# A change to a kernel

A Trainium2 kernel in raw Bass for eight cores. Each change is traced through the code before it is run; then its result is given, and at the end why.

## The inputs

From the reference program:

~~~python
kernel_name = 'mk_conv_seq_d1_conv_nhwc64_785c9d'
~~~

The reference program's inputs, by name, type and shape, before any split over the cores:

~~~text
x: float32 [2, 256, 64, 64]
L0_conv_spiral_eye: float32 [4096, 4096]
L0_conv_despiral_eye: float32 [4096, 4096]
L0_conv_despiral_r_eye: float32 [4096, 4096]
L0_conv_ln_gamma: float32 [256]
L0_conv_ln_beta: float32 [256]
L0_conv_m1_in_proj: float32 [256, 1024]
L0_conv_m1_conv_w: float32 [512, 4]
L0_conv_m1_conv_b: float32 [512]
L0_conv_m1_x_proj: float32 [512, 48]
L0_conv_m1_dt_w: float32 [16, 512]
L0_conv_m1_dt_b: float32 [512]
L0_conv_m1_A_log: float32 [512, 16]
L0_conv_m1_D: float32 [512]
L0_conv_m1_out_proj: float32 [512, 256]
L0_conv_m2_in_proj: float32 [256, 1024]
L0_conv_m2_conv_w: float32 [512, 4]
L0_conv_m2_conv_b: float32 [512]
L0_conv_m2_x_proj: float32 [512, 48]
L0_conv_m2_dt_w: float32 [16, 512]
L0_conv_m2_dt_b: float32 [512]
L0_conv_m2_A_log: float32 [512, 16]
L0_conv_m2_D: float32 [512]
L0_conv_m2_out_proj: float32 [512, 256]
L0_conv_conv_w: float32 [256, 512]
L0_conv_conv_b: float32 [256]
~~~

## The kernel

This version passes the check below. Parts that the changes do not touch are left out, as marked.

~~~python
from contextlib import ExitStack
import concourse.bass as bass
from concourse import mybir
F32 = mybir.dt.float32
BF16 = mybir.dt.bfloat16
I32 = mybir.dt.int32
ALU = mybir.AluOpType
ACT = mybir.ActivationFunctionType
CORES = 8
P = 128
BATCH, DIM, L = 2, 256, 4096
DIRS = 2
SHARES = CORES // BATCH
LO = L // SHARES
DIN, DS, DTR, TAPS = 512, 16, 16, 4
T = 512
NCH = L // T
KD = DIM // P
KI = DIN // P
# ... lines 20 to 22 left out
UNITS = DIRS * NCH
# ... lines 24 to 28 left out
W = 2 * DS
LAG = 2
RING = 5
BC_RING = 4
EYE_RING = 4
X_RING = 4
STEPS = {0: [("x2", 2)], 1: [("x3", 2)], 3: [("t0", -1), ("t1", -1), ("t2", -1), ("t3", -1)], 4: [("c0", 2)],
         5: [("c1", 2)], 6: [("d0", 1), ("d1", 1)], 7: [("d2", 1), ("d3", 1)], 8: [("c2", 2)], 9: [("c3", 2)],
# ... lines 37 to 56 stand in the diff
class Carve:
    def __init__(self, arena):
        self.arena, self.at = arena, 0
    def take(self, n):
        a = self.arena[:, self.at:self.at + n]
        self.at += n
        assert self.at <= self.arena.shape[1]
        return a
class Early:
    TILES = 3
    def __init__(self, arena, sem):
# ... lines 68 to 70 left out
        folds = Carve(arena[:, self.folds_at:words - L])
        self.op_t = [folds.take(KD * DIN).rearrange("p (k n) -> p k n", k=KD) for _ in range(DIRS)]
        self.cw_t = [folds.take(KD * DIM).rearrange("p (k n) -> p k n", k=KD) for _ in range(DIRS)]
        self.eyes_at = self.folds_at - self.TILES * L
# ... lines 75 to 87 stand in the diff
        return Carve(arena[:, self.free_at:self.eyes_at])
    def load_x_weights(self, queue, t, d):
        queue.dma_start(self.w_in[:, :, 0:DIN], t["in_proj"][d][:, :, 0:DIN]).then_inc(self.w_x_ld, 16)
# ... lines 91 to 100 stand in the diff
            return ctx.enter_context(nc.semaphore(name))
        def psum(name, shape):
            return ctx.enter_context(nc.psum_tensor(name, shape, F32))
        y_ps = psum("y_ps", [P, KI, T])
        da_ps = psum("da_ps", [P, 2, T])
        g_ps = psum("g_ps", [P, 2, T])
        words = 52 * 1024 - 512
# ... lines 108 to 120 stand in the diff
    iota = early.iota
    eye = c.take(EYE_RING * L).rearrange("p (i n) -> p i n", i=EYE_RING)
    copied = c.take(L // 2).bitcast(BF16)
    marked = early.eye[:, early.TILES - 1]
    mark, total, good, clipped = c.take(NT), c.take(NT), c.take(NT), c.take(NT)
    count, ones, eps = c.take(1), c.take(1), c.take(1)
    ident, rev, gb = early.ident, c.take(P), c.take(2 * KD)
# ... lines 128 to 134 left out
    iota_ld, const_ld = sem("iota_ld"), sem("const_ld")
    eye_ld = [sem(f"eye_ld{i}") for i in range(EYE_RING)]
    x_got = [sem(f"x_got{i}") for i in range(X_RING)]
    mark_done, total_done, zeroed, link_done, counted = (
        sem("mark_done"), sem("total_done"), sem("zeroed"), sem("link_done"), sem("counted"))
    clip_done, row_ready, stat_done, mv_done = sem("clip_done"), sem("row_ready"), sem("stat_done"), sem("mv_done")
    ln_done, rstd_done, xn_done = sem("ln_done"), sem("rstd_done"), sem("xn_done")
    tr_done, tr_used, xt_out = sem("tr_done"), sem("tr_used"), [sem("xt_out0"), sem("xt_out1")]
    STATS, NORM, TAKE = 2, 3, 4
    with nc.Block() as block:
        @block.sync
        def _(sp):
            sp.dma_start(iota, t["iota"].to_broadcast([P, L])).then_inc(iota_ld, 16)
            for i in range(NT):
# ... lines 149 to 151 left out
                sp.dma_start(eye[:, i % EYE_RING], t["eyes"][i]).then_inc(eye_ld[i % EYE_RING], 16)
                if i == EYE_RING:
# ... lines 154 to 167 stand in the diff
        @block.vector
        def _(dve):
            def find(i):
# ... lines 171 to 173 left out
                nc.vector.scalar_tensor_tensor(marked, eye[:, i % EYE_RING], 0.0, iota, ALU.not_equal,
                                               ALU.mult, accum_out=mark[:, i:i + 1]).then_inc(mark_done, 1)
# ... lines 176 to 189 left out
            def normalise(i):
                dve.wait_ge(rstd_done, i + 1)
                dve.wait_ge(mv_done, i + 1)
                if i >= 2:
# ... lines 194 to 200 stand in the diff
            nc.vector.memset(total, 0.0).then_inc(zeroed, 1)
            dve.wait_ge(zeroed, 4)
# ... lines 203 to 225 left out
        def _(act):
# ... lines 227 to 269 left out
        def _(pe):
# ... lines 271 to 284 left out
        def _(pool):
# ... lines 286 to 292 left out
def dense_prologue(nc, t, arena, early, y_ps, g_ps, xt_scr, perm, sem):
    c = early.free(arena)
    ident, rev, gb, eps = c.take(P), c.take(P), c.take(2 * KD), c.take(1)
# ... lines 296 to 303 left out
    const_ld, x_ld, s_ld = sem("dense_const_ld"), sem("dense_x_ld"), [sem("s_ld0"), sem("s_ld1")]
# ... lines 305 to 308 left out
    with nc.Block() as block:
        @block.sync
        def _(sp):
# ... lines 312 to 331 left out
        def _(pe):
# ... lines 333 to 358 left out
        def _(dve):
            gathered = dve.value_load(perm[0:1, 0:1], min_val=0, max_val=1)
            with dve.If(gathered == 0):
                nc.vector.memset(eps, EPS).then_inc(eps_set, 1)
                for i in range(NT):
                    dve.wait_ge(acc_done, i + 1)
                    nc.vector.bn_stats(stats[:, i % 2], y_ps[:, i % 2, 0:DIM]).then_inc(stat_done, 1)
# ... lines 366 to 371 left out
                    nc.vector.tensor_scalar(xn[:, i % 2], y_ps[:, i % 2, 0:DIM], mv[:, i % 2, 0:1],
                                            rstd[:, i % 2:i % 2 + 1], ALU.subtract, ALU.mult).then_inc(xn_done, 1)
        @block.scalar
        def _(act):
# ... lines 376 to 386 left out
            with act.If(gathered == 0):
# ... lines 388 to 390 left out
                for i in range(NT):
# ... lines 392 to 394 left out
                    nc.scalar.activation(rstd[:, i % 2:i % 2 + 1], lnv[:, i % 2:i % 2 + 1], ACT.Exp,
                                         scale=-0.5).then_inc(rstd_done, 1)
# ... lines 397 to 404 stand in the diff
    conv_w = [a[:, 0:KI * TAPS].rearrange("p (k a) -> p k a", k=KI) for a in small]
    conv_b = [a[:, KI * TAPS:KI * (TAPS + 1)] for a in small]
    dt_b = [a[:, KI * (TAPS + 1):KI * (TAPS + 2)] for a in small]
    d_skip = [a[:, KI * (TAPS + 2):KI * (TAPS + 3)] for a in small]
# ... lines 409 to 412 left out
    skip_diag = [c.take(KI * P).rearrange("p (k n) -> p k n", k=KI) for _ in range(DIRS)]
    w_out = [c.take(KI * DIM).rearrange("p (k n) -> p k n", k=KI) for _ in range(DIRS)]
    x_in = [c.take(KD * T).rearrange("p (k n) -> p k n", k=KD) for _ in range(2)]
    x_pre = c.take(KI * (T + PAD)).rearrange("p (k n) -> p k n", k=KI)
    xs = [c.take(KI * T).rearrange("p (k n) -> p k n", k=KI) for _ in range(2)]
    zs = [c.take(KI * T).rearrange("p (k n) -> p k n", k=KI)]
    dt_x = c.take(KI * T).rearrange("p (k n) -> p k n", k=KI)
    y_tok = dt_x
# ... lines 421 to 428 stand in the diff
    mark_half = c.take(2 * DIRS * NTO).rearrange("p (h i) -> p h i", h=2)
    count, ones = c.take(1), c.take(1)
    marked = u[0].rearrange("p k n -> p (k n)")
    copied = delta[1].rearrange("p k n -> p (k n)").bitcast(BF16)
    late = Carve(arena[:, early.eyes_at:])
    u.append(late.take(KI * T).rearrange("p (k n) -> p k n", k=KI))
    hb = [late.take(KI * T).rearrange("p (k n) -> p k n", k=KI) for _ in range(RING)]
    assert early.eyes_at + late.at == early.folds_at
    b_bc = [late.take(T) for _ in range(BC_RING)]
    c_bc = [late.take(T) for _ in range(BC_RING)]
    zs.append(late.take(KI * T).rearrange("p (k n) -> p k n", k=KI))
    yg = late.take(KI * T).rearrange("p (k n) -> p k n", k=KI)
    small_ld, fold_ld, eye_ld = early.small_ld, early.fold_ld, early.eye_ld
    cleared, diag_ready, a_exped, a_ready = sem("cleared"), sem("diag_ready"), sem("a_exped"), sem("a_ready")
    x_ld = [sem("xin_ld0"), sem("xin_ld1")]
# ... lines 444 to 465 stand in the diff
            for b in range(2):
                sp.dma_start(x_in[b], xt_scr[b].rearrange("p (k n) -> p k n", k=KD)).then_inc(x_ld[b], 16)
            for i in range(TILES - 1, DIRS * NTO):
                if i >= TILES:
# ... lines 470 to 494 stand in the diff
                at = INDEX[kind, n, s]
                bank = g_ps[:, at % 2]
                if at >= 2:
                    pe.wait_ge(taken, at - 1)
                if kind == "w":
# ... lines 500 to 510 stand in the diff
                        pe.wait_ge(x_ld[n % 2], 16 * (n // 2 + 1))
                        if n % NCH == 0:
                            pe.wait_ge(early.w_x_ld, 16 * (n // NCH + 1))
                    if kind == "z0":
                        pe.wait_ge(early.w_z_ld, 16 * (n // NCH + 1))
# ... lines 516 to 519 left out
                elif kind[0] == "c":
                    j = int(kind[1])
                    if kind == "c0":
                        pe.wait_ge(diag_ready, n // NCH + 1)
                    for a in range(TAPS):
                        m = nc.tensor.matmul(bank, conv_diag[:, j, a], x_pre[:, j, a:a + T],
                                             start=(a == 0), stop=(a == TAPS - 1))
                elif kind == "proj":
# ... lines 528 to 539 stand in the diff
                    if j == 0:
                        pe.wait_ge(y_out, TC * (n + 1))
                    for q in range(TC):
                        m = nc.tensor.transpose(bank[:, q * P:(q + 1) * P], y_tok[:, q, j * P:(j + 1) * P], ident)
                else:
                    i = int(kind[1])
                    if i == 0:
                        pe.wait_ge(gated, KI * (n + 1))
                    for q in range(2):
                        for k in range(KI):
                            tok = (2 * i + q) * P
                            m = nc.tensor.matmul(bank[:, q * DIM:(q + 1) * DIM], yg[:, k, tok:tok + P],
# ... lines 552 to 561 stand in the diff
                                         skip_group_check=True)
                if k == KI - 1:
                    m.then_inc(summed, 1)
            def skips(n):
                if n == 0:
                    pe.wait_ge(cleared, 1)
                    pe.wait_ge(perm_set, 1)
                for q in range(TC):
                    if n:
                        pe.wait_ge(y_out, TC * (n - 1) + q + 1)
# ... lines 572 to 578 stand in the diff
            pe.wait_ge(link_done, 5)
            nc.tensor.matmul(y_ps[0:1, 0, 0:1], ones, count, start=True, stop=True).then_inc(counted, 1)
            for n in range(UNITS):
                for s in range(DS):
# ... lines 583 to 597 left out
        def _(act):
# ... lines 599 to 610 stand in the diff
                    act.wait_ge(carried, n - n // NCH)
                if kind == "c0" and n >= 2:
                    act.wait_ge(u_ready, n - 1)
                if kind[0] == "z" and n >= 2:
                    act.wait_ge(gated, KI * (n - 2) + int(kind[1]) + 1)
                if kind == "d0" and n:
# ... lines 617 to 629 stand in the diff
                    j = int(kind[1])
                    if kind == "c3" and (n + 1) % NCH:
                        nc.scalar.activation(x_pre[:, :, 0:PAD], x_pre[:, :, T:T + PAD], ACT.Copy).then_inc(carried, 1)
                    m = nc.scalar.activation(xs[n % 2][:, j], bank, ACT.Identity, bias=conv_b[n // NCH][:, j:j + 1])
# ... lines 634 to 640 stand in the diff
                elif kind[0] == "t":
                    m = nc.scalar.activation(yg[:, int(kind[1])], bank, ACT.Copy)
                else:
# ... lines 644 to 656 stand in the diff
            def silu_x(n):
                act.wait_ge(taken, took("c3", n))
                nc.scalar.activation(xs[n % 2], xs[n % 2], ACT.Silu).then_inc(silu_x_done, 1)
            def silu_z(n):
                act.wait_ge(taken, took("z3", n))
                nc.scalar.activation(zs[n % 2], zs[n % 2], ACT.Silu).then_inc(silu_z_done, 1)
            def softplus(i, n):
                of = i % 2
                blocks = slice(of * (KI // 2), (of + 1) * (KI // 2))
                half = delta[n % 2][:, blocks]
                if i < 2:
                    act.wait_ge(taken, took(("d1", "d3")[i], n))
                if i >= 2:
                    act.wait_ge(soft, SOFTS * n + i - 1)
                if i < 2:
                    nc.scalar.activation(half, dt_x[:, blocks], ACT.Relu, scale=-1.0, bias=clip).then_inc(soft, 1)
# ... lines 673 to 676 left out
            act.wait_ge(small_ld, 16 * DIRS)
            for d in range(DIRS):
                nc.scalar.activation(a_exp[d], a_log[d], ACT.Exp).then_inc(a_exped, 1)
            act.wait_ge(cleared, 1)
            def row_sums(i):
# ... lines 682 to 684 left out
                nc.scalar.activation(copied, eye[:, i % TILES], ACT.Copy,
                                     accum_out=total[:, i:i + 1]).then_inc(total_done, 1)
            tiles = list(range(DIRS * NTO))
            for at, p in enumerate(FOLDED + FIRST_FRONT):
# ... lines 689 to 703 stand in the diff
            while tiles:
# ... lines 705 to 708 left out
            for n in range(UNITS):
                act.wait_ge(delta_ready, n + 1)
                front = n + 1 < UNITS
                for s in range(DS):
                    todo = step_products(n, s)
# ... lines 714 to 774 stand in the diff
                pool.wait_ge(res_out, 16 * NCH)
                pool.wait_ge(bu_ready, UNITS * DS)
                for i in range(NTO):
                    pool.indirect_dma_start(u[1].rearrange("p k n -> p (k n)")[:, i * DIM:(i + 1) * DIM], None, tok_scr[0:L],
                                            bass.IndirectOffsetOnAxis(ap=rows[:, NT + i:NT + i + 1], axis=0)
# ... lines 780 to 813 stand in the diff
            nc.vector.memset(total, 0.0)
            nc.vector.memset(x_pre[:, :, 0:PAD], 0.0)
            for d in range(DIRS):
                nc.vector.memset(state[d], 0.0)
# ... lines 818 to 825 stand in the diff
                nc.vector.tensor_scalar(a_neg[d].rearrange("p k s -> p (k s)"), a_exp[d], -1.0, None,
                                        ALU.mult).then_inc(a_ready, 1)
            dve.wait_ge(cleared, 1)
            def find(i):
                for half in range(2):
# ... lines 831 to 835 left out
                    nc.vector.scalar_tensor_tensor(marked, eye[:, i % TILES, cols], 0.0, iota[:, cols], ALU.not_equal,
# ... lines 837 to 845 stand in the diff
                ins.then_inc(link_done, 1)
# ... lines 847 to 851 left out
            link(nc.vector.scalar_tensor_tensor(good, mark, 2.0 * MARK, good, ALU.is_lt, ALU.mult))
            link(nc.vector.scalar_tensor_tensor(good, total, 1.0, good, ALU.is_equal, ALU.mult))
            link(nc.vector.reduce_sum(count, good, mybir.AxisListType.X))
# ... lines 855 to 900 stand in the diff
                nc.vector.tensor_tensor(yg[:, k], yg[:, k], zs[(UNITS - 1) % 2][:, k], ALU.mult).then_inc(gated, 1)
def epilogue(nc, t, arena, early, y_ps, tok_scr, rows, perm, got_ld, sem):
    c = Carve(arena)
# ... lines 904 to 910 left out
    bias_ld, res_ld, d_ld = sem("bias_ld"), sem("res_ld"), [sem(f"d_ld{i}") for i in range(NB)]
    d_used, out_ready, out_st = sem("d_used"), sem("out_ready"), sem("out_st")
    added = sem("added")
    with nc.Block() as block:
        @block.sync
        def _(sp):
            sp.dma_start(bias, t["bias"].to_broadcast([P, DIM])).then_inc(bias_ld, 16)
            gathered = sp.value_load(perm[0:1, 1:2], min_val=0, max_val=1)
            with sp.If(gathered == 0):
                for j in range(UNITS):
                    sp.dma_start(res_sb[:, j * TC:(j + 1) * TC],
                                 tok_scr[j * T:(j + 1) * T].rearrange("(q p) n -> p q n", p=P)).then_inc(res_ld, 16)
# ... lines 923 to 928 left out
        def _(pool):
# ... lines 930 to 937 left out
        def _(act):
# ... lines 939 to 943 left out
        def _(pe):
            gathered = pe.value_load(perm[0:1, 1:2], min_val=0, max_val=1)
            with pe.If(gathered == 0):
                pe.wait_ge(res_ld, 16 * UNITS)
# ... lines 948 to 958 left out
        def _(dve):
            dve.wait_ge(bias_ld, 16)
            gathered = dve.value_load(perm[0:1, 1:2], min_val=0, max_val=1)
            with dve.If(gathered == 1):
                for i in range(NTO):
                    dve.wait_ge(got_ld[i], 16 * DIRS)
# ... lines 965 to 967 left out
            with dve.Else():
                for i in range(NTO):
                    dve.wait_ge(d_used, NB * (i + 1))
                    nc.vector.tensor_tensor(out_sb[:, i], y_ps[:, i % 2, 0:DIM], bias, ALU.add).then_inc(out_ready, 1)
def kernel(**inputs):
# ... lines 973 to 975 left out
    def blocks(a):
        return a.reshape(-1, P, a.shape[-1]).transpose(1, 0, 2)
# ... lines 978 to 991 stand in the diff
            v[m + "_dt_b"].reshape(KI, P).T, v[m + "_D"].reshape(KI, P).T,
            blocks(v[m + "_A_log"]).reshape(P, -1)], 1)),
        "x_proj": both(lambda m: blocks(v[m + "_x_proj"])),
# ... lines 995 to 1024 left out
~~~

## The check

Each version is built for the chip and then run in the instruction-level simulator with its race detector on. The run must end, and the outputs must be finite and agree with the reference within bounds. A version can fail by a data race, a semaphore race, a deadlock, NaN or inf, wrong values, a read of memory that it has not written, or a refusal by the build. The simulator fills memory that was never written with NaN and refuses most reads of bytes that still belong to an earlier tile.

## Change 1, to the kernel above

~~~diff
--- before.py
+++ after.py
@@ -37,20 +37,18 @@
          10: [("z0", 1), ("z1", 1)], 11: [("z2", 1), ("z3", 1)], 13: [("o0", -1), ("o1", -1)], 14: [("proj", 2)],
          15: [("x0", 3), ("x1", 3)]}
 SILU_AFTER = 12
-GRAB = {s: (2, 1, 1, 9) if s == SILU_AFTER + 1 else (1, 1, 0, 9) for s in range(DS)}
+GRAB = (1, 1, 0, 9)
 MAKE = (2, 0, 9, 0)
-POOL_C = tuple(s for s in range(DS) if s not in (2, 3, 4, 5))
+POOL_TWO = (1, 2, 9, 10, 11, 12)
+def vector_blocks(s):
+    return KI - 2 if s in POOL_TWO else KI - 1
 def step_products(n, s):
-    ahead = n * DS + s + 2
-    broadcasts = [(kind, ahead // DS, ahead % DS) for kind in "BC" if ahead < UNITS * DS]
-    others = [(kind, n + later, None) for kind, later in STEPS.get(s, []) if 0 <= n + later < UNITS]
-    return others + broadcasts if s == SILU_AFTER + 1 else broadcasts + others
+    return [(kind, n + later, None) for kind, later in STEPS.get(s, []) if 0 <= n + later < UNITS]
 def unit_products(kinds, n):
     return [(kind + str(j), n, None) for kind in kinds for j in range(KI)]
 FOLDED = [("w", d, k) for d in range(DIRS) for k in range(KI)]
 FIRST_FRONT = (unit_products("xc", 0) + unit_products("xc", 1) + unit_products("z", 0) + [("proj", 0, None)]
-               + unit_products("d", 0) + [("B", 0, 0), ("C", 0, 0), ("B", 0, 1), ("C", 0, 1)]
-               + [("proj", 1, None), ("x0", 2, None), ("x1", 2, None)])
+               + unit_products("d", 0) + [("proj", 1, None), ("x0", 2, None), ("x1", 2, None)])
 TAIL = unit_products("t", UNITS - 1) + [("o0", UNITS - 1, None), ("o1", UNITS - 1, None)]
 PRODUCTS = FOLDED + FIRST_FRONT + [p for n in range(UNITS) for s in range(DS) for p in step_products(n, s)] + TAIL
 INDEX = {p: i for i, p in enumerate(PRODUCTS)}
@@ -75,13 +73,12 @@
         self.eye = arena[:, self.eyes_at:self.folds_at].rearrange("p (i n) -> p i n", i=self.TILES)
         c = Carve(arena)
         self.ident = c.take(P)
-        self.sel = c.take(W * P // 2).bitcast(BF16).rearrange("p (s n) -> p s n", s=W)
         self.w_in = c.take(KD * 2 * DIN).rearrange("p (k n) -> p k n", k=KD)
         self.small = [c.take(KI * (TAPS + 1 + 1 + 1 + DS)) for _ in range(DIRS)]
-        self.w_proj = c.take(KI * P).rearrange("p (k n) -> p k n", k=KI)
+        self.w_proj = c.take(KI * (W + DTR)).rearrange("p (k n) -> p k n", k=KI)
         self.w_dt = c.take(DIN)
         self.free_at = c.at
-        self.sel_ld, self.small_ld, self.fold_ld, self.w_zero = sem("sel_ld"), sem("small_ld"), sem("fold_ld"), sem("w_zero")
+        self.small_ld, self.fold_ld = sem("small_ld"), sem("fold_ld")
         self.w_x_ld, self.w_z_ld, self.w_proj_ld = sem("w_x_ld"), sem("w_z_ld"), sem("w_proj_ld")
         self.eye_ld = [sem(f"despiral_ld{i}") for i in range(self.TILES)]
     def free(self, arena):
@@ -91,10 +88,9 @@
     def load_z_weights(self, queue, t, d):
         queue.dma_start(self.w_in[:, :, DIN:], t["in_proj"][d][:, :, DIN:]).then_inc(self.w_z_ld, 16)
     def load_projections(self, queue, t, d):
-        for r in range(3):
-            queue.dma_start(self.w_proj[:, :, r * W:(r + 1) * W], t["x_proj"][d][:, :, DTR:]).then_inc(self.w_proj_ld, 16)
-        queue.dma_start(self.w_proj[:, :, 3 * W:3 * W + DTR], t["x_proj"][d][:, :, 0:DTR]).then_inc(self.w_proj_ld, 16)
-        queue.dma_start(self.w_dt[3 * W:3 * W + DTR], t["dt_w"][d]).then_inc(self.w_proj_ld, 16)
+        queue.dma_start(self.w_proj[:, :, 0:W], t["x_proj"][d][:, :, DTR:]).then_inc(self.w_proj_ld, 16)
+        queue.dma_start(self.w_proj[:, :, W:], t["x_proj"][d][:, :, 0:DTR]).then_inc(self.w_proj_ld, 16)
+        queue.dma_start(self.w_dt[W:W + DTR], t["dt_w"][d]).then_inc(self.w_proj_ld, 16)
 def build(nc, t):
     with ExitStack() as ctx:
         def sem(name):
@@ -108,13 +104,14 @@
         arena = ctx.enter_context(nc.sbuf_tensor("arena", [P, words], F32))
         xt_scr = nc.dram_tensor("xt_scr", (UNITS, P, KD * T), F32).ap()
         tok_scr = nc.dram_tensor("tok_scr", (DIRS * L, DIM), F32).ap()
+        bc_scr = nc.dram_tensor("bc_scr", (UNITS, W, T), F32).ap()
         rows = ctx.enter_context(nc.sbuf_tensor("rows", [P, NEYE], I32))
         perm = ctx.enter_context(nc.sbuf_tensor("perm", [1, 2], I32))
         early = Early(arena, sem)
         got_ld = [sem(f"got_ld{i}") for i in range(NTO)]
         find_and_gather(nc, t, arena, early, y_ps, g_ps, xt_scr, rows, perm, sem)
         dense_prologue(nc, t, arena, early, y_ps, g_ps, xt_scr, perm, sem)
-        scan_phase(nc, t, arena, early, y_ps, da_ps, g_ps, xt_scr, tok_scr, rows, perm, got_ld, sem)
+        scan_phase(nc, t, arena, early, y_ps, da_ps, g_ps, xt_scr, tok_scr, bc_scr, rows, perm, got_ld, sem)
         epilogue(nc, t, arena, early, y_ps, tok_scr, rows, perm, got_ld, sem)
 def find_and_gather(nc, t, arena, early, y_ps, g_ps, xt_scr, rows, perm, sem):
     c = early.free(arena)
@@ -154,14 +151,12 @@
                     sp.dma_start(ident, t["ident"]).then_inc(const_ld, 16)
                     sp.dma_start(rev, t["rev"]).then_inc(const_ld, 16)
                     sp.dma_start(gb, t["ln"]).then_inc(const_ld, 16)
-            sp.dma_start(early.sel[0:3 * W], t["sel"]).then_inc(early.sel_ld, 16)
             for d in range(DIRS):
                 sp.dma_start(early.small[d], t["small"][d]).then_inc(early.small_ld, 16)
                 sp.dma_start(early.op_t[d], t["out_proj"][d]).then_inc(early.fold_ld, 16)
                 sp.dma_start(early.cw_t[d], t["conv_w"][d]).then_inc(early.fold_ld, 16)
             early.load_x_weights(sp, t, 0)
             early.load_z_weights(sp, t, 0)
-            sp.wait_ge(early.w_zero, 1)
             early.load_projections(sp, t, 0)
             for i in range(early.TILES - 1):
                 sp.dma_start(early.eye[:, i], t["eyes"][NT + i]).then_inc(early.eye_ld[i], 16)
@@ -194,7 +189,6 @@
                     dve.wait_ge(tr_done, i - 1)
                 nc.vector.tensor_scalar(xn[:, i % 2], x_tok[:, i % X_RING], mv[:, i % 2, 0:1], rstd[:, i % 2:i % 2 + 1],
                                         ALU.subtract, ALU.mult).then_inc(xn_done, 1)
-            nc.vector.memset(early.w_proj, 0.0).then_inc(early.w_zero, 1)
             nc.vector.memset(eps, EPS).then_inc(zeroed, 1)
             nc.vector.memset(ones, 1.0).then_inc(zeroed, 1)
             nc.vector.memset(mark, 0.0).then_inc(zeroed, 1)
@@ -397,8 +391,8 @@
                     if i:
                         take_transposes(i - 1)
                 take_transposes(NT - 1)
-def scan_phase(nc, t, arena, early, y_ps, da_ps, g_ps, xt_scr, tok_scr, rows, perm, got_ld, sem):
-    ident, sel, w_in, small, w_proj, w_dt = early.ident, early.sel, early.w_in, early.small, early.w_proj, early.w_dt
+def scan_phase(nc, t, arena, early, y_ps, da_ps, g_ps, xt_scr, tok_scr, bc_scr, rows, perm, got_ld, sem):
+    ident, w_in, small, w_proj, w_dt = early.ident, early.w_in, early.small, early.w_proj, early.w_dt
     eye, iota, op_t, cw_t, TILES = early.eye, early.iota, early.op_t, early.cw_t, early.TILES
     c = early.free(arena)
     clip = c.take(1)
@@ -421,8 +415,6 @@
     delta = [c.take(KI * T).rearrange("p (k n) -> p k n", k=KI) for _ in range(2)]
     u = [c.take(KI * T).rearrange("p (k n) -> p k n", k=KI)]
     proj = c.take(T)
-    rest = c.take(T)
-    parts = [c.take(T // 2).bitcast(BF16) for _ in range(2)]
     res = c.take(TC * DIM).rearrange("p (q n) -> p q n", q=TC)
     state = [c.take(DS * KI).rearrange("p (s k) -> p s k", s=DS) for _ in range(DIRS)]
     mark, total, good = c.take(DIRS * NTO), c.take(DIRS * NTO), c.take(DIRS * NTO)
@@ -444,22 +436,24 @@
     mark_done, total_done, link_done = sem("despiral_marked"), sem("despiral_summed"), sem("despiral_link")
     counted, perm_set = sem("despiral_counted"), sem("perm_set")
     made, taken = sem("made"), sem("taken")
-    silu_x_done, silu_z_done, split_act, split_dve = sem("silu_x_done"), sem("silu_z_done"), sem("split_act"), sem("split_dve")
+    silu_x_done, silu_z_done = sem("silu_x_done"), sem("silu_z_done")
+    bc_out, b_ld, c_ld = sem("bc_out"), [sem(f"b_ld{i}") for i in range(BC_RING)], [sem(f"c_ld{i}") for i in range(BC_RING)]
     soft, delta_ready, u_ready = sem("soft"), sem("delta_ready"), sem("u_ready")
     bu_ready, da_ready, scanned = sem("bu_ready"), sem("da_ready"), sem("scanned")
-    saved, hc_part, hc_last, summed, gated = sem("saved"), sem("hc_part"), sem("hc_last"), sem("summed"), sem("gated")
+    saved, hc_vector, hc_pool, summed, gated = sem("saved"), sem("hc_vector"), sem("hc_pool"), sem("summed"), sem("gated")
     res_out, y_out, carried = sem("res_out"), sem("y_out"), sem("carried")
-    W_PROJ_LOADS = 16 * 5
+    W_PROJ_LOADS = 16 * 3
     SOFTS = 6
     SOFT_AT = [(7, 1), (8, 1), (9, 1), (10, 0), (10, 2), (11, 1)]
-    REST_AFTER = 13
     C_LAG = 2
     GATE_AFTER = 4
+    U_AFTER = 14
     LAST0 = NCH - 1
     def took(kind, n, s=None):
         return INDEX[kind, n, s] + 1
-    def pool_times_c(g):
-        return g // DS * len(POOL_C) + sum(s <= g % DS for s in POOL_C)
+    def vector_times_c(g, k):
+        whole = sum(vector_blocks(s) for s in range(DS))
+        return g // DS * whole + sum(vector_blocks(s) for s in range(g % DS)) + min(k + 1, vector_blocks(g % DS))
     with nc.Block() as block:
         @block.sync
         def _(sp):
@@ -470,25 +464,18 @@
                     sp.wait_ge(mark_done, 2 * (i - TILES + 1))
                     sp.wait_ge(total_done, i - TILES + 1)
                 sp.dma_start(eye[:, i % TILES], t["eyes"][NT + i]).then_inc(eye_ld[i % TILES], 16)
-            sp.wait_ge(made, took("z3", 0))
-            sp.dma_start(x_in[0], xt_scr[2].rearrange("p (k n) -> p k n", k=KD)).then_inc(x_ld[0], 16)
-            for n in range(UNITS + 1):
-                if n == LAST0 - 2:
-                    sp.wait_ge(made, took("x3", LAST0))
-                    early.load_x_weights(sp, t, 1)
-                if n + 3 < UNITS:
-                    sp.wait_ge(made, took("z3", n + 1))
-                    sp.dma_start(x_in[(n + 1) % 2], xt_scr[n + 3].rearrange("p (k n) -> p k n", k=KD)
-                                 ).then_inc(x_ld[(n + 1) % 2], 16)
-                if n == LAST0 - 1:
-                    sp.wait_ge(made, took("d3", LAST0))
-                    early.load_projections(sp, t, 1)
-                    sp.wait_ge(made, took("z3", LAST0))
-                    early.load_z_weights(sp, t, 1)
-                if n:
-                    sp.wait_ge(taken, took("o1", n - 1))
-                    sp.dma_start(tok_scr[(n - 1) * T:n * T].rearrange("(q p) n -> p q n", p=P), res).then_inc(res_out, 16)
-            sp.wait_ge(res_out, 16 * UNITS)
+            for g in range(UNITS * DS):
+                n, s = divmod(g, DS)
+                if s == 0:
+                    sp.wait_ge(bc_out, 16 * (n + 1))
+                if g >= BC_RING:
+                    sp.wait_ge(bu_ready, g - BC_RING + 1)
+                sp.dma_start(b_bc[g % BC_RING], bc_scr[n, s:s + 1].to_broadcast([P, T])).then_inc(b_ld[g % BC_RING], 16)
+                if g >= BC_RING:
+                    sp.wait_ge(hc_pool, g - BC_RING + 1)
+                    sp.wait_ge(hc_vector, vector_times_c(g - BC_RING, KI))
+                sp.dma_start(c_bc[g % BC_RING], bc_scr[n, DS + s:DS + s + 1].to_broadcast([P, T])
+                             ).then_inc(c_ld[g % BC_RING], 16)
         @block.tensor
         def _(pe):
             def make(kind, n, s):
@@ -500,11 +487,6 @@
                     for i in range(KD):
                         m = nc.tensor.matmul(bank[:, 0:DIM], op_t[n][:, i, s * P:(s + 1) * P], cw_t[n][:, i],
                                              start=(i == 0), stop=(i == KD - 1))
-                elif kind in "BC":
-                    if s == 0 and kind == "B":
-                        pe.wait_ge(split_act, 3 * n + 3)
-                    row = s + (DS if kind == "C" else 0)
-                    m = nc.tensor.matmul(bank, sel[0:3 * W, row], parts[n % 2][0:3 * W], start=True, stop=True)
                 elif kind[0] in "xz":
                     j = int(kind[1])
                     if kind == "x0":
@@ -528,12 +510,13 @@
                     pe.wait_ge(silu_x_done, n + 1)
                     pe.wait_ge(early.w_proj_ld, W_PROJ_LOADS * (n // NCH + 1))
                     for k in range(KI):
-                        m = nc.tensor.matmul(bank, w_proj[:, k], xs[n % 2][:, k], start=(k == 0), stop=(k == KI - 1))
+                        m = nc.tensor.matmul(bank[0:W + DTR], w_proj[:, k], xs[n % 2][:, k],
+                                             start=(k == 0), stop=(k == KI - 1))
                 elif kind[0] == "d":
                     j = int(kind[1])
                     if j == 0:
                         pe.wait_ge(taken, took("proj", n))
-                    m = nc.tensor.matmul(bank, w_dt[3 * W:3 * W + DTR, j * P:(j + 1) * P], proj[3 * W:3 * W + DTR],
+                    m = nc.tensor.matmul(bank, w_dt[W:W + DTR, j * P:(j + 1) * P], proj[W:W + DTR],
                                          start=True, stop=True)
                 elif kind[0] == "t":
                     j = int(kind[1])
@@ -552,10 +535,10 @@
                                                  w_out[n // NCH][:, k], start=(k == 0), stop=(k == KI - 1))
                 m.then_inc(made, 1)
             def sum_state(g, k):
-                if k == 0:
-                    pe.wait_ge(hc_part, 2 * (g + 1))
-                if k == KI - 1:
-                    pe.wait_ge(hc_last, pool_times_c(g))
+                if k < vector_blocks(g % DS):
+                    pe.wait_ge(hc_vector, vector_times_c(g, k))
+                elif k == vector_blocks(g % DS):
+                    pe.wait_ge(hc_pool, g + 1)
                 for q in range(TC):
                     m = nc.tensor.matmul(y_ps[:, q, k * P:(k + 1) * P], hb[g % RING][:, k, q * P:(q + 1) * P], ident,
                                          is_transpose=True, start=False, stop=(g % DS == DS - 1),
@@ -572,7 +555,6 @@
                     for k in range(KI):
                         nc.tensor.matmul(y_ps[:, q, k * P:(k + 1) * P], xs[n % 2][:, k, q * P:(q + 1) * P],
                                          skip_diag[n // NCH][:, k], start=(k == 0), stop=False, skip_group_check=True)
-            pe.wait_ge(early.sel_ld, 16)
             pe.wait_ge(fold_ld, 16 * 2 * DIRS)
             for p in FOLDED + FIRST_FRONT:
                 make(*p)
@@ -599,12 +581,6 @@
             def take(kind, n, s):
                 at = INDEX[kind, n, s]
                 bank = g_ps[:, at % 2]
-                g = n * DS + s if kind in "BC" else None
-                if kind == "B" and g >= BC_RING:
-                    act.wait_ge(bu_ready, g - BC_RING + 1)
-                if kind == "C" and g >= BC_RING:
-                    act.wait_ge(hc_part, 2 * (g - BC_RING + 1))
-                    act.wait_ge(hc_last, pool_times_c(g - BC_RING))
                 if kind == "x0" and n == 0:
                     act.wait_ge(cleared, 1)
                 if kind == "x0" and n % NCH:
@@ -617,13 +593,11 @@
                     act.wait_ge(delta_ready, n)
                 if kind == "o0" and n:
                     act.wait_ge(res_out, 16 * n)
+                if kind == "proj" and n:
+                    act.wait_ge(bc_out, 16 * n)
                 act.wait_ge(made, at + 1)
                 if kind == "w":
                     m = nc.scalar.activation(w_out[n][:, s], bank[:, 0:DIM], ACT.Copy)
-                elif kind == "B":
-                    m = nc.scalar.activation(b_bc[g % BC_RING], bank, ACT.Copy)
-                elif kind == "C":
-                    m = nc.scalar.activation(c_bc[g % BC_RING], bank, ACT.Copy)
                 elif kind[0] == "x":
                     m = nc.scalar.activation(x_pre[:, int(kind[1]), PAD:PAD + T], bank, ACT.Copy)
                 elif kind[0] == "c":
@@ -634,7 +608,7 @@
                 elif kind[0] == "z":
                     m = nc.scalar.activation(zs[n % 2][:, int(kind[1])], bank, ACT.Copy)
                 elif kind == "proj":
-                    m = nc.scalar.activation(proj[0:3 * W + DTR], bank[0:3 * W + DTR], ACT.Copy)
+                    m = nc.scalar.activation(proj[0:W + DTR], bank[0:W + DTR], ACT.Copy)
                 elif kind[0] == "d":
                     j = int(kind[1])
                     m = nc.scalar.activation(dt_x[:, j], bank, ACT.Identity, bias=dt_b[n // NCH][:, j:j + 1])
@@ -644,13 +618,32 @@
                     i = int(kind[1])
                     m = nc.scalar.activation(res[:, 2 * i:2 * i + 2].rearrange("p q n -> p (q n)"), bank, ACT.Copy)
                 m.then_inc(taken, 1)
-            def first_part(n):
-                act.wait_ge(taken, took("proj", n))
-                nc.scalar.activation(parts[n % 2][0:3 * W], proj[0:3 * W], ACT.Copy).then_inc(split_act, 1)
-            def next_part(i, n):
-                rows = (2 - i) * W
-                act.wait_ge(split_dve, 2 * n + i + 1)
-                nc.scalar.activation(parts[n % 2][0:rows], rest[0:rows], ACT.Copy).then_inc(split_act, 1)
+            def after(kind, n, s):
+                if kind == "proj":
+                    act.wait_ge(taken, took("proj", n))
+                    act.dma_start(bc_scr[n], proj[0:W]).then_inc(bc_out, 16)
+                elif kind == "o1":
+                    act.wait_ge(taken, took("o1", n))
+                    act.dma_start(tok_scr[n * T:(n + 1) * T].rearrange("(q p) n -> p q n", p=P), res).then_inc(res_out, 16)
+                elif kind == "x3" and n == LAST0:
+                    early.load_x_weights(act, t, 1)
+                elif kind == "z3":
+                    if n + 2 < UNITS:
+                        act.dma_start(x_in[n % 2], xt_scr[n + 2].rearrange("p (k n) -> p k n", k=KD)).then_inc(x_ld[n % 2], 16)
+                    if n == LAST0:
+                        early.load_projections(act, t, 1)
+                        early.load_z_weights(act, t, 1)
+            def save(e):
+                g, k = divmod(e, KI)
+                last = da_ps[:, k % 2, T - 1:T] if k < vector_blocks(g % DS) else hb[g % RING][:, k, T - 1:T]
+                act.wait_ge(scanned, e + 1)
+                nc.scalar.activation(state[g // (DS * NCH)][:, g % DS, k:k + 1], last, ACT.Copy).then_inc(saved, 1)
+            def wait_bank(e):
+                g, k = divmod(e, KI)
+                if k < vector_blocks(g % DS):
+                    act.wait_ge(hc_vector, vector_times_c(g, k))
+                else:
+                    act.wait_ge(scanned, e + 1)
             def take_sums(n, q):
                 act.wait_ge(summed, (n + 1) * DS)
                 nc.scalar.activation(y_tok[:, q], y_ps[:, q], ACT.Copy).then_inc(y_out, 1)
@@ -689,15 +682,12 @@
                 if tiles and at == tiles[0] * 2 + 1:
                     row_sums(tiles.pop(0))
                 take(*p)
+                after(*p)
                 if p[0] == "z3":
                     silu_x(0)
                     silu_x(1)
                     silu_z(0)
                     nc.scalar.preload_act_table_set("natural_log_exp_and_others")
-                if p[0] == "proj":
-                    first_part(p[1])
-                    next_part(0, p[1])
-                    next_part(1, p[1])
                 if p[0] == "d3":
                     for i in range(SOFTS):
                         softplus(i, 0)
@@ -714,61 +704,70 @@
                     for k in range(KI):
                         e = (n * DS + s) * KI + k
                         if e >= 2:
-                            act.wait_ge(scanned, e - 1)
+                            wait_bank(e - 2)
                         nc.scalar.activation(da_ps[:, k % 2], delta[n % 2][:, k], ACT.Exp,
                                              scale=a_neg[n // NCH][:, k, s:s + 1]).then_inc(da_ready, 1)
+                        if e:
+                            save(e - 1)
                         if s == LAG and k < TC // 2 and n:
                             take_sums(n - 1, 2 * k)
                             take_sums(n - 1, 2 * k + 1)
                         if front and (s, k) in SOFT_AT:
                             softplus(SOFT_AT.index((s, k)), n + 1)
-                        for _ in range(GRAB[s][k]):
+                        for _ in range(GRAB[k]):
                             if not todo:
                                 break
                             p = todo.pop(0)
                             take(*p)
-                            if p[0] == "proj":
-                                first_part(n + 2)
-                    if n + 2 < UNITS and s == 15:
-                        next_part(0, n + 2)
-                    if 1 <= n < UNITS - 1 and s == 1:
-                        next_part(1, n + 1)
+                            after(*p)
                     if front and s == SILU_AFTER:
                         if n + 2 < UNITS:
                             silu_x(n + 2)
                         silu_z(n + 1)
                         nc.scalar.preload_act_table_set("natural_log_exp_and_others")
+            save(UNITS * DS * KI - 1)
             for q in range(TC):
                 take_sums(UNITS - 1, q)
             for p in TAIL:
                 take(*p)
+                after(*p)
+            act.wait_ge(res_out, 16 * UNITS)
         @block.gpsimd
         def _(pool):
             def times_c(g):
-                h = hb[g % RING][:, KI - 1]
-                pool.wait_ge(saved, g + 1)
-                nc.gpsimd.tensor_tensor(h, h, c_bc[g % BC_RING], ALU.mult).then_inc(hc_last, 1)
+                first = vector_blocks(g % DS)
+                h = hb[g % RING][:, first:]
+                pool.wait_ge(saved, (g + 1) * KI)
+                pool.wait_ge(c_ld[g % BC_RING], 16 * (g // BC_RING + 1))
+                nc.gpsimd.tensor_tensor(h, h, c_bc[g % BC_RING].unsqueeze(1).to_broadcast([P, KI - first, T]),
+                                        ALU.mult).then_inc(hc_pool, 1)
+            def times_step(n):
+                pool.wait_ge(silu_x_done, n + 1)
+                pool.wait_ge(delta_ready, n + 1)
+                nc.gpsimd.tensor_tensor(u[n % 2], delta[n % 2], xs[n % 2], ALU.mult).then_inc(u_ready, 1)
             def gate(n, k):
                 pool.wait_ge(taken, took(f"t{k}", n))
                 pool.wait_ge(silu_z_done, n + 1)
                 nc.gpsimd.tensor_tensor(yg[:, k], yg[:, k], zs[n % 2][:, k], ALU.mult).then_inc(gated, 1)
             pool.wait_ge(mark_done, 2 * DIRS * NTO)
+            times_step(0)
             for n in range(UNITS):
                 pool.wait_ge(u_ready, n + 1)
                 for s in range(DS):
                     g = n * DS + s
-                    pool.wait_ge(taken, took("B", n, s))
+                    pool.wait_ge(b_ld[g % BC_RING], 16 * (g // BC_RING + 1))
                     if g >= RING:
                         pool.wait_ge(summed, g - RING + 1)
                     nc.gpsimd.tensor_tensor(hb[g % RING], u[n % 2], b_bc[g % BC_RING].unsqueeze(1).to_broadcast([P, KI, T]),
                                             ALU.mult).then_inc(bu_ready, 1)
-                    if g >= C_LAG and (g - C_LAG) % DS in POOL_C:
+                    if g >= C_LAG:
                         times_c(g - C_LAG)
+                    if n + 1 < UNITS and s == U_AFTER:
+                        times_step(n + 1)
                     if n and 0 <= s - GATE_AFTER < KI:
                         gate(n - 1, s - GATE_AFTER)
             for g in range(UNITS * DS - C_LAG, UNITS * DS):
-                if g % DS in POOL_C:
-                    times_c(g)
+                times_c(g)
             pool.wait_ge(perm_set, 1)
             gathered = pool.value_load(perm[0:1, 1:2], min_val=0, max_val=1)
             with pool.If(gathered == 1):
@@ -780,34 +779,19 @@
                                             ).then_inc(got_ld[i], 16)
         @block.vector
         def _(dve):
-            def leave_rest(i, n):
-                rows = (3 - 2 * i) * W
-                dve.wait_ge(split_act, 3 * n + i + 1)
-                if i:
-                    dve.wait_ge(split_dve, 2 * n + 1)
-                nc.vector.tensor_tensor(rest[0:rows], (rest if i else proj)[0:rows], parts[n % 2][0:rows],
-                                        ALU.subtract).then_inc(split_dve, 1)
-            def step_sizes_and_u(n):
+            def step_sizes(n):
                 dve.wait_ge(soft, SOFTS * (n + 1))
                 nc.vector.tensor_tensor(delta[n % 2], delta[n % 2], dt_x, ALU.max).then_inc(delta_ready, 1)
-                dve.wait_ge(silu_x_done, n + 1)
-                dve.wait_ge(delta_ready, n + 1)
-                nc.vector.tensor_tensor(u[n % 2], delta[n % 2], xs[n % 2], ALU.mult).then_inc(u_ready, 1)
             def taps_on_diagonals(d):
                 for k in range(KI):
                     for a in range(TAPS):
                         m = nc.vector.tensor_scalar(conv_diag[:, k, a], ident, conv_w[d][:, k, a:a + 1], None, ALU.mult)
                 m.then_inc(diag_ready, 1)
-            def save(g):
-                dve.wait_ge(scanned, (g + 1) * KI)
-                nc.vector.tensor_copy(state[g // (DS * NCH)][:, g % DS], hb[g % RING][:, :, T - 1]).then_inc(saved, 1)
-            def times_c(g, part):
-                first, blocks = ((0, 2), (2, KI - 3 if g % DS in POOL_C else KI - 2))[part]
-                h = hb[g % RING][:, first:first + blocks]
-                dve.wait_ge(saved, g + 1)
-                dve.wait_ge(taken, took("C", g // DS, g % DS))
-                nc.vector.tensor_tensor(h, h, c_bc[g % BC_RING].unsqueeze(1).to_broadcast([P, blocks, T]),
-                                        ALU.mult).then_inc(hc_part, 1)
+            def times_c(g, k):
+                dve.wait_ge(c_ld[g % BC_RING], 16 * (g // BC_RING + 1))
+                dve.wait_ge(scanned, g * KI + k + 1)
+                nc.vector.tensor_tensor(hb[g % RING][:, k], da_ps[:, k % 2], c_bc[g % BC_RING],
+                                        ALU.mult).then_inc(hc_vector, 1)
             nc.vector.memset(clip, SP_CLIP)
             nc.vector.memset(ones, 1.0)
             nc.vector.memset(mark_half, 0.0)
@@ -818,8 +802,8 @@
             dve.wait_ge(small_ld, 16 * DIRS)
             for d in range(DIRS):
                 for k in range(KI):
-                    nc.vector.tensor_scalar(skip_diag[d][:, k], ident, d_skip[d][:, k:k + 1], None, ALU.mult)
-            nc.vector.memset(rest, 0.0).then_inc(cleared, 1)
+                    m = nc.vector.tensor_scalar(skip_diag[d][:, k], ident, d_skip[d][:, k:k + 1], None, ALU.mult)
+            m.then_inc(cleared, 1)
             taps_on_diagonals(0)
             dve.wait_ge(a_exped, DIRS)
             for d in range(DIRS):
@@ -837,9 +821,6 @@
                                                    ALU.mult, accum_out=mark_half[:, half, i:i + 1]).then_inc(mark_done, 1)
             for i in range(DIRS * NTO):
                 find(i)
-                if i == REST_AFTER:
-                    leave_rest(0, 0)
-                    leave_rest(1, 0)
             links = [0]
             def link(ins):
                 links[0] += 1
@@ -855,46 +836,30 @@
             for d in range(DIRS):
                 nc.vector.tensor_scalar(rows[:, NT + d * NTO:NT + (d + 1) * NTO], mark[:, d * NTO:(d + 1) * NTO],
                                         float(d * L - MARK), None, ALU.add)
-            step_sizes_and_u(0)
-            leave_rest(0, 1)
-            leave_rest(1, 1)
+            step_sizes(0)
             dve.wait_ge(counted, 1)
             nc.vector.tensor_scalar(perm[:, 1:2], y_ps[0:1, 0, 0:1], float(DIRS * LO), None,
                                     ALU.is_equal).then_inc(perm_set, 1)
             for n in range(UNITS):
                 front = n + 1 < UNITS
-                if n:
-                    dve.wait_ge(saved, n * DS)
                 for s in range(DS):
                     g = n * DS + s
-                    behind = s and not (front and s == SILU_AFTER + 1)
                     dve.wait_ge(bu_ready, g + 1)
                     for k in range(KI):
-                        if behind and k == 1:
-                            save(g - 1)
-                        if behind and k == 2:
-                            times_c(g - 1, 0)
                         dve.wait_ge(da_ready, g * KI + k + 1)
-                        nc.vector.tensor_tensor_scan(hb[g % RING][:, k], da_ps[:, k % 2], hb[g % RING][:, k],
+                        if n:
+                            dve.wait_ge(saved, (g - DS) * KI + k + 1)
+                        h = da_ps[:, k % 2] if k < vector_blocks(s) else hb[g % RING][:, k]
+                        nc.vector.tensor_tensor_scan(h, da_ps[:, k % 2], hb[g % RING][:, k],
                                                      state[n // NCH][:, s, k:k + 1], ALU.mult, ALU.add).then_inc(scanned, 1)
-                    if behind:
-                        times_c(g - 1, 1)
-                    if n + 2 < UNITS and s == 14:
-                        leave_rest(0, n + 2)
-                    if 1 <= n < UNITS - 1 and s == 0:
-                        leave_rest(1, n + 1)
+                        if k < vector_blocks(s):
+                            times_c(g, k)
                     if front and s == SILU_AFTER:
-                        save(g)
-                        times_c(g, 0)
-                        times_c(g, 1)
-                        step_sizes_and_u(n + 1)
+                        step_sizes(n + 1)
                     if n == LAST0 - 2 and s == 14:
                         dve.wait_ge(taken, took("c3", LAST0))
                         nc.vector.memset(x_pre[:, :, 0:PAD], 0.0)
                         taps_on_diagonals(1)
-                save(g)
-                times_c(g, 0)
-                times_c(g, 1)
             for k in range(KI):
                 dve.wait_ge(taken, took(f"t{k}", UNITS - 1))
                 dve.wait_ge(silu_z_done, UNITS)
@@ -978,14 +943,12 @@
     def both(f):
         return np.ascontiguousarray(np.stack([f("m1"), f("m2")]))
     v = {k[len("L0_conv_"):] if k != "x" else k: np.asarray(a) for k, a in inputs.items()}
-    bf16 = mybir.dt.np(BF16)
     shared = {
         "spiral": v["spiral_eye"].reshape(NT, P, NT, P).transpose(0, 3, 2, 1),
         "iota": (MARK + np.arange(L, dtype=np.float32))[None],
         "ln": np.concatenate([v["ln_gamma"].reshape(KD, P).T, v["ln_beta"].reshape(KD, P).T], 1),
         "ident": np.eye(P, dtype=np.float32),
         "rev": np.eye(P, dtype=np.float32)[::-1],
-        "sel": np.repeat(np.tile(np.eye(W, dtype=np.float32), (3, 1))[:, :, None], P, 2).astype(bf16),
         "in_proj": both(lambda m: blocks(v[m + "_in_proj"])),
         "small": both(lambda m: np.concatenate([
             blocks(v[m + "_conv_w"]).reshape(P, -1), v[m + "_conv_b"].reshape(KI, P).T,
~~~

### Trace

1. Hunks in order.
- Schedule: GRAB becomes `(1, 1, 0, 9)`, POOL_TWO and `vector_blocks` appear, and the B/C products go.
- Early: `sel` goes, `w_proj` shrinks to 48 columns per block, and its loads drop to three.
- `bc_scr` in DRAM is new; `w_zero` and its memset go.
- `rest` and `parts` go. `bc_out`, `b_ld`, `c_ld`, `hc_vector`, `hc_pool` arrive.
- SP becomes the B/C broadcast loader.
- PE: proj has 48 rows, w_dt uses rows 32:48, `sum_state` has new waits.
- ACT: DMAs in `after`, `save` and `wait_bank`.
- Pool: u, and the last one or two blocks times C.
- DVE: scans into `da_ps`, then multiplies each block by C.

2. Projection. `bank[0:W + DTR]` is 48 partitions from a 48-column stationary. `proj[0:48]` reads exactly what was written. `w_dt[32:48]` and `proj[32:48]` start on partition 32, a legal row tile, with K=16. Three loads give 48 = `W_PROJ_LOADS`. The zero memset covered only gap columns 112:128, which no longer exist.

3. Is `bc_scr` written before it is read? ACT waits `taken` for proj, then issues the store. SP waits `bc_out >= 16 * (n + 1)`. The next proj copy waits `bc_out >= 16 * n`, so stores are serial and `proj` is not overwritten while read. For n=0, 1 and 15 the waits are 16, 32 and 256. The completion increment is the ordering the Trainium skill's DMA page asks for.

4. b_bc and c_bc lie over the folds and are now filled early. For g=0..3 SP waits only for `bc_out` 16. PE finished FOLDED before proj 0, and ACT took proj 0, so the fold reads are over. Could c_bc[3] reach `iota`, still read by find? After folds_at, late takes 4096 words, then zs[1] and yg with 4096 more, all inside the arena by the Carve assert. iota is the last 4096 words (`words - L`). So c_bc ends at or before iota.

5. Ring reuse. g=4: the b load waits bu_ready 1; the c load waits hc_pool 1 and `vector_times_c(0, 4)`. Step 0 has vector_blocks 3, so 3. Step 1 has 2 blocks. One unit sums to 10*3+6*2 = 42. For g=20 the c wait covers g=16: 42+3 = 45, the true number of DVE multiplies through that step. Each slot's semaphore gets its next 16 only after its consumers have passed.

6. DVE order, e=0: wait da_ready 1, scan to bank 0, wait scanned 1, multiply to hb[0] block 0. The scan has one PSUM tensor input, `da_ps`, with `hb` in SBUF; the output is fp32. In place is one ascending scan. At g=16 the wait is `(g - DS) * KI + k + 1` = k+1, ordering the state read after ACT's save. The save's write comes after `scanned` e+1, so it cannot pass the scan's read.

7. Does ACT overwrite a bank too early? Exp e waits `wait_bank(e - 2)`. For e=2 it is `hc_vector >= 1`, so the multiply of e=0 is complete. For e=5, e-2=3 is a Pool block whose scan went to hb, and scanned 4 suffices. save(e-2) is earlier on ACT: exp e-1, save(e-2), exp e. The same-engine read precedes the write in a strict FIFO. Unlike a read after a write, this is no stale-data case.

8. Are the save and the multiply apart? Both `save(e)` on ACT (`act.wait_ge(scanned, e + 1)`) and `times_c` on DVE (`dve.wait_ge(scanned, g * KI + k + 1)`) start from the same count and read bank k%2. No edge separates them. Both are reads, so no bytes can change and it is no memory race. The Trainium skill's PSUM page, however, counts ScalarE-read with VectorE-read in one bank and quadrant as a collision on silicon. Whether this simulator's detector counts two reads is not shown. This stays open.

9. Pool. `times_c(g)` waits saved (g+1)*4, so all last columns are saved before hb is scaled, and waits c_ld. Step 1 scales blocks 2:4, step 0 block 3:4. PE waits `hc_vector` for k below vector_blocks and `hc_pool` g+1 at the first Pool block; block 3 in step 1 is covered by its predecessor. Each block gets C once.

10. u. times_step(0) writes u[0], aliased with `marked`, after mark_done of every find. u[1] and hb lie over eyes; they are touched after delta_ready, which DVE posts after the links. Their guarding lines for total are partly left out, but that position is unchanged. c0 for n+2 overwrites xs after u_ready n+1, i.e. u of unit n. That holds for n=0, 7 and 13.

11. Deadlock. At s=14 Pool waits delta_ready n+2; DVE posts it after s=12, needing c_ld of s=12, hence hc_pool of s=8, long done. soft reaches 6*(n+2) at ACT (11,1). ACT's save(e-1) needs scan e-1, whose exp is already issued, and whose predecessor multiply needs c_ld g, hence Pool's g-4 product, made in iteration g-2. Pool's bu at g needs summed g-4, from a product two iterations older. `take_sums` at s=2 needs the last Pool product of the previous unit, made at Pool s=1. PE's interleaving in lines 583 to 597 is left out and unchanged. No cycle appears.

12. Weight and x reloads on ACT. x3(7) is taken in unit 5 at s=1, and x0(8) is made at s=15 after w_x_ld 32. z3(7) comes at unit 6 s=11, after proj(7) and d3(7); proj(8) is at s=14 and waits 96. x_in[0] takes xt_scr[2] after z3(0), and x0(2) waits 32. x_in[1] takes unit 3 at unit 0 s=11, before x0(3) at s=15.

13. Outputs. The res store follows `taken` o1; the next o0 waits res_out 16*n. ACT ends with `res_out, 16 * UNITS`, replacing SP's final wait. `cleared` moves to the last skip_diag instruction, behind the memsets on DVE; the removed `rest` needs none.

14. Weighing. Counts, ring waits, aliases and saved state close. The riskiest new access is DVE's scan output in `da_ps`, closed against ACT's overwrite by `act.wait_ge(hc_vector, vector_times_c(g, k))`. The remaining exposure is the read-with-read bank sharing of step 8, which would be a bank conflict if the detector counts it. The forecast is a pass, with that reservation.

Verdict before the run: it passes the check (chance of passing: 64 in 100).

### Result

The version failed with a data race.

~~~text
PsumBankConflict: PSUM bank conflict (core 0): Activation READ(da_ps) and the earlier DVE READ(da_ps) both use PSUM bank 4, partitions 0-31, and nothing orders them: the earlier instruction is DVE instruction #277 and engine Activation is only synchronized with DVE instructions through #276.
Prior Instruction I-19353 : DVE TensorTensor wait:S[scanned]>=1 out=[dt.float32@arena_set+34304:[[52736, 128], [1, 512]]] in=[dt.float32@da_ps_set:[[1024, 128], [1, 512]], dt.float32@arena_set+46592:[[52736, 128], [1, 512]]] op=AluOpType.mult  update:S[hc_vector]++1
Current Instruction I-12014 : ACT Activation wait:S[scanned]>=1 out=[dt.float32@arena_set+28421:[[52736, 128], [1, 1]]] in=[dt.float32@da_ps_set+511:[[1024, 128], [1, 1]], 0, 1, 0] func=ActivationFunctionType.Copy  update:S[saved]++1
~~~

## Trying a fix

Step 8 already found it: ACT `save(0)` reads `da_ps` bank 4 (offset 511) on `scanned` 1, covering DVE through #276, the scan; #277 is the multiply's read. The save must follow the multiply; `wait_bank(e)` supplies exactly that count and keeps `scanned` for Pool blocks.

~~~diff
--- before.py
+++ after.py
@@ -637,5 +637,5 @@
                 g, k = divmod(e, KI)
                 last = da_ps[:, k % 2, T - 1:T] if k < vector_blocks(g % DS) else hb[g % RING][:, k, T - 1:T]
-                act.wait_ge(scanned, e + 1)
+                wait_bank(e)
                 nc.scalar.activation(state[g // (DS * NCH)][:, g % DS, k:k + 1], last, ACT.Copy).then_inc(saved, 1)
             def wait_bank(e):
~~~

The multiply posts `hc_vector` before the save reads the bank. DVE's next access there, scan e+2, waits for an exponential issued after that save. The last block of every step still waits for `scanned`. The multiply needs only its scan and `c_ld`, whose Pool product is four steps older, so no cycle appears. A second fault may be hidden in the new loads or aliases, since the run stopped at the first step. Chance of passing: 77 in 100.

The patched version failed with a data race.

~~~text
RaceCondition: Single-core race (core 0)
WRITE(da_ps) without proper synchronization with prior op READ(da_ps) which is Activation instruction #312, but this WRITE is only synchronized with Activation instructions through #309.
Prior Instruction I-12014 : ACT Activation wait:S[hc_vector]>=1 out=[dt.float32@arena_set+28421:[[52736, 128], [1, 1]]] in=[dt.float32@da_ps_set+511:[[1024, 128], [1, 1]], 0, 1, 0] func=ActivationFunctionType.Copy  update:S[saved]++1
Current Instruction I-12016 : ACT Activation wait:S[hc_vector]>=1 out=[dt.float32@da_ps_set:[[1024, 128], [1, 512]]] in=[dt.float32@arena_set+21765:[[52736, 128], [1, 512]], 0, dt.float32@arena_set+3225:[[52736, 128], [1, 1]], 0] func=ActivationFunctionType.Exp  update:S[da_ready]++1
~~~

### A second try, on top of the first

The first fault is gone: `save(0)` (I-12014) now waits for `hc_vector` 1. The race it hid now shows, also between those ACT instructions. The save, #312, reads `da_ps` bank 0; I-12016 is the exponential of e=2 and overwrites that bank. Its `wait_bank(0)` asks only for DVE's multiply, and ACT is synchronized with its own work through #309, short of the save. Step 7 of the trace took engine order for enough; the change moved the save to ACT without a wait. Each exponential e needs `save(e - 2)` complete, so `saved >= e - 1`. That save itself waited for the multiply, or for `scanned` at a Pool block, so this one wait replaces `wait_bank(e - 2)` and mends every bank reuse.

~~~diff
--- before.py
+++ after.py
@@ -705,5 +705,5 @@
                         e = (n * DS + s) * KI + k
                         if e >= 2:
-                            wait_bank(e - 2)
+                            act.wait_ge(saved, e - 1)
                         nc.scalar.activation(da_ps[:, k % 2], delta[n % 2][:, k], ACT.Exp,
                                              scale=a_neg[n // NCH][:, k, s:s + 1]).then_inc(da_ready, 1)
~~~

`save(e - 2)` is issued after exponential e-1 and before e, and raises `saved` to e-1, so the wait is satisfiable and closes the overwrite. `da_ready` of e carries the save to DVE's next scan in that bank. Increments of `saved` beyond the count come after the wait on ACT. Most other same-engine reuses pass through a wait already, such as `bc_out`, `res_out` or `summed`. A later fault in the DMA or ring reuse remains possible. Chance of passing: 80 in 100.

The patched version passed the check.

The run confirms both orders: each save from `da_ps` after its multiply, and each exponential after the save of e-2; the patched version was not run on a chip. The patch cures both faults and keeps the change. At a Pool block it orders more than the bank needs: the exponential waits for a save that reads `hb`, where `scanned` would do. In the text of the second try, "`da_ps` bank 0" is the tensor's first half, not the PSUM bank number. The save there was not "without a wait" of its own, since it waited for `scanned`; what was missing is a wait for the save's completion before the exponential that overwrites its bank.

## Why change 1 failed

The first rule stands in the message and on the Trainium skill's PSUM page: two engines may not use one bank and quadrant together, two reads included. Before the change, DVE copied the state from `hb` and only its scans read `da_ps`.

The second rule is the check's: a compute write over bytes that an earlier compute instruction of the same engine reads needs that instruction's completion, and program order does not supply it. Before the change ACT only wrote `da_ps`, and `scanned` covered its only reader.

A chip can be harmed by the first fault: the page measured ScalarE-read with VectorE-read as `PSUM_COLLISION`, mostly with wrong data. How often a one-column read would meet the multiply was not run. No chip run shows harm from the second.

The trace in hindsight. Step 8 found the exact pair and quoted the rule, then left it open: "Whether this simulator's detector counts two reads is not shown." Step 14 kept it as a reservation and still forecast a pass. The run shows that the detector does count them. The phrase "no memory race" relied on unchanged bytes, which the bank rule does not consider.

Step 7 closed save(e-2) before exp e by FIFO order alone: "The same-engine read precedes the write in a strict FIFO." The second run refused that order, and the patched version passes with a completion wait there.

Step 11 misses by one: `summed` g-4 ends with step g-5, whose Pool product is made in iteration g-3, three iterations older. Its conclusion of no cycle is unaffected. Step 2 is loose too: the removed memset zeroed all of `early.w_proj`, and columns 112:128 were only the part that no load then overwrote; its removal is still harmless.

To carry over. When a scan's result moves from SBUF into PSUM, list every engine that reads or writes that bank in the same quadrant, and require an order between each two accesses by different engines, even read with read. Two consumers on different engines released by the same semaphore count are not ordered with each other by it. Where a compute instruction of one engine reads bytes and a later one of that engine overwrites them, the check also requires that the write is ordered after the read's completion, by a wait or an explicit drain.
